# A change to a kernel

A Trainium2 kernel in raw Bass. Each change is traced through the code before it is run; then its result is given, and at the end why.

## The inputs

From the reference program:

~~~python
kernel_name = 'mk_seq_postln_d1_jaxref_r4_e8e2b7'
~~~

The reference program's inputs, by name, type and shape:

~~~text
L0_attn_x: float32 [8, 512, 256]
L0_attn_Wk: float32 [256, 256]
L0_attn_Wq: float32 [256, 256]
L0_attn_Wv: float32 [256, 256]
L0_attn_Wo: float32 [256, 256]
L0_attn_bo: float32 [256]
L0_attn_kln_g: float32 [16]
L0_attn_kln_b: float32 [16]
L0_attn_qln_g: float32 [16]
L0_attn_qln_b: float32 [16]
L0_ffn_router_w: float32 [8, 256]
L0_ffn_router_b: float32 [8]
L0_ffn_temperature: float32 [1]
L0_ffn_wg: float32 [8, 256, 512]
L0_ffn_wp: float32 [8, 256, 512]
L0_ffn_wo: float32 [8, 512, 256]
~~~

## The kernel

This version passes the check below. Parts that the changes do not touch are left out, as marked.

~~~python
from contextlib import ExitStack
import concourse.bass as bass
from concourse import mybir
P = 128
NB, T, EMB = 8, 512, 256
H, D = 16, 16
E, FF, K = 8, 512, 2
TT = T // P
NT = NB * TT
EC = EMB // P
FC = FF // P
HH = H // 2
# ... lines 13 to 17 left out
SLOT_TILES = NB * T * K // P + E
SLOTS = SLOT_TILES * P
HOTS = 8
# ... lines 21 to 24 left out
AX = mybir.AxisListType.X
# ... lines 26 to 29 left out
U32 = mybir.dt.uint32
MAXB = 6
# ... lines 32 to 35 left out
STB = 3
def at_least(engine, semaphore, value):
    if not isinstance(value, int) or value > 0:
        engine.wait_ge(semaphore, value)
# ... lines 40 to 57 left out
        self.engine, self.semaphore, self.count = engine, semaphore, count
# ... lines 59 to 62 left out
def layer(nc, x, Wk, Wq, Wv, Wo, bo, kln_g, kln_b, qln_g, qln_b, router_w, router_b,
# ... lines 64 to 67 left out
    x1_tiles = x1_dram.rearrange("(b t p) e -> b p t e", b=NB, p=P)
    ys_dram = nc.dram_tensor("ys_dram", [NB * T * K + SLOTS, EMB], F32, kind="Internal").ap()
    with ExitStack() as ctx:
        def sb(name, shape, dt=F32, where=ctx):
            return where.enter_context(nc.sbuf_tensor(name, shape, dt))
        def bank(name, shape=(P, 512), dt=F32, where=ctx):
            return where.enter_context(nc.psum_tensor(name, list(shape), dt))
# ... lines 75 to 82 stand in the diff
        ident_b = sb("ident_b", [P, P], BF16)
        ones = sb("ones", [P, P])
        ones_b = sb("ones_b", [P, P], BF16)
        before_b = sb("before_b", [P, P], BF16)
        mask_ij = sb("mask_ij", [P, P], BF16)
        mask_ji = sb("mask_ji", [P, P], BF16)
        eps_col = sb("eps_col", [P, 1])
# ... lines 90 to 123 left out
        headsT = a("headsT", [P, 2, T])
        y_stats = a("y_stats", [P, TT, 6])
        y_mv = a("y_mv", [P, TT, 2])
        yn = [a(f"yn{i}", [P, TT]) for i in range(5)]
        y_rstd = a("y_rstd", [P, TT])
        x1T = headsT
# ... lines 130 to 141 stand in the diff
        col_diag = f("col_diag", [NB * E, NB * E])
        gates = f("gates", [P, NT, E])
        best = f("best", [P, NT, 8])
        best_at = f("best_at", [P, NT, 8], U32)
        best_atf = f("best_atf", [P, NT, K])
        expert_iota = f("expert_iota", [P, E])
        chosen = [f(f"chosen{k}", [P, NT, E]) for k in range(K)]
        chosen_b = f("chosen_b", [P, NT, E], BF16)
        counts = f("counts", [P, NT, E])
        scan = [f(f"scan{i}", [P, NT, E]) for i in range(2)]
        n_tiles_i = f("n_tiles_i", [P, E], I32)
        n_tiles_j = f("n_tiles_j", [P, E], I32)
# ... lines 154 to 159 stand in the diff
        slot_i = f("slot_i", [P, K, NT], I32)
# ... lines 161 to 167 stand in the diff
        unfilled_row = f("unfilled_row", [P, SLOT_TILES])
        unfilled = f("unfilled", [P, SLOT_TILES])
        send_to = f("send_to", [P, SLOT_TILES], U32)
        token_of = f("token_of", [P, SLOT_TILES], U32)
        top_sum = f("top_sum", [P, NT])
        top_gate = f("top_gate", [P, NT, K])
        tile_iota = f("tile_iota", [P, SLOT_TILES])
# ... lines 175 to 200 stand in the diff
        pv_bank = bank("pv_bank", where=psum_a)
        prep_bank = [bank(f"prep_bank{i}", where=psum_a) for i in range(PREPB)]
        out_bank = bank("out_bank", where=psum_a)
        other_bank = st_bank + [pv_bank]
        g_bank, p_bank, h_bank, y_bank = other_bank
        x_bank = prep_bank[0]
# ... lines 207 to 212 left out
        experts_loaded = sem("experts_loaded")
# ... lines 214 to 255 left out
        iotas_ready = sem("iotas_ready")
        x1_loaded = sem("x1_loaded")
        tile_equal = sem("tile_equal")
        tile_coded = sem("tile_coded")
        row_hot_v = sem("row_hot_v")
        row_apart = sem("row_apart")
# ... lines 262 to 265 left out
        x_at_ready = sem("x_at_ready")
        y_at_ready = sem("y_at_ready")
        slots_ready = sem("slots_ready")
        tiles_ready = sem("tiles_ready")
# ... lines 270 to 275 stand in the diff
        hid_ready = sem("hid_ready")
        hid_turned = sem("hid_turned")
        hidT_ready = sem("hidT_ready")
        yo_full = sem("yo_full")
# ... lines 280 to 407 left out
        def note_maxima(b, half, p, some=range(MAXB)):
# ... lines 409 to 441 left out
        def out_done(engine, step, after=1):
            engine.wait_ge(out_taken, step[0] + after)
        def prep_done(engine, step):
            _, k, uses = step
            engine.wait_ge(prep_taken[k], uses + 1)
        def row_hots(engine, i, op):
            some = slice(i * HOTS, (i + 1) * HOTS)
            rows = slot_row[:, :, :].rearrange("p k t -> p (k t)")[:, some]
            return engine.tensor_tensor(row_hot[:, some, :], rows.unsqueeze(2).broadcast_to([P, HOTS, P]),
                                        row_iota[:, :].unsqueeze(1).broadcast_to([P, HOTS, P]), op)
        def scale_shift(engine, s, gained, shifted, u):
            v = normed[:, :, s * P:(s + 1) * P].rearrange("p t (h d) -> p t h d", d=D)
            engine.tensor_tensor(v, v, gains[:, s:s + 1, :].unsqueeze(2).broadcast_to([P, TT, HH, D]),
                                 ALU.mult).then_inc(gained, 1)
            engine.wait_ge(gained, u + 1)
            engine.tensor_tensor(v, v, shifts[:, s:s + 1, :].unsqueeze(2).broadcast_to([P, TT, HH, D]),
                                 ALU.add).then_inc(shifted, 1)
        block = ctx.enter_context(nc.Block())
        @block.sync
        def _(sp):
            for i, w in enumerate((Wq, Wk, Wv, Wo)):
                sp.dma_start(w_rows[:, i, :, :], w.rearrange("(c p) e -> p c e", p=P)).then_inc(inputs_loaded, 16)
            sp.dma_start(x_in[:, :, :], x_tiles[0]).then_inc(x_loaded, 16)
            sp.dma_start(rw_rows[:, :], router_w).then_inc(inputs_loaded, 16)
            rows = ((gains[:, 0, :], qln_g), (gains[:, 1, :], kln_g), (shifts[:, 0, :], qln_b),
                    (shifts[:, 1, :], kln_b), (bo_row[:, :], bo), (rb_row[:, :], router_b))
            for to, row in rows:
                sp.dma_start(to, row.partition_broadcast(P)).then_inc(inputs_loaded, 16)
            sp.dma_start(temp_col[:, :], temperature.partition_broadcast(P)).then_inc(inputs_loaded, 16)
            sp.dma_start(x_res[:, :, :], x_tiles[0]).then_inc(res_loaded, 16)
            def load_x(b):
                sp.wait_ge(prep_full, prep("x", b.after(-1), 0, EC - 1)[0] + 1)
# ... lines 474 to 479 left out
            def save_x1(b):
                sp.wait_ge(x1_ready, TT * (b.at + 1))
                sp.dma_start(x1_tiles[bass.ds(b.at, 1)].rearrange("o p t e -> (o p) t e"), x1).then_inc(
                    x1_saved, 16)
            load_x(Batch(1))
            with sp.Fori(1, NB - 1) as at:
                load_x(Batch(at, 2).after(1))
                load_residual(Batch(at, 2))
                save_x1(Batch(at, 2).after(-1))
            load_residual(Batch(NB - 1))
            save_x1(Batch(NB - 2))
# ... lines 491 to 500 stand in the diff
            for par in range(2):
                sp.wait_ge(yo_sent[par], 16 * (SLOT_TILES // 2))
            y_rows = ys_dram[0:NB * T * K, :].rearrange("(t p k) e -> t p k e", p=P, k=K)
            def load_two(g, half):
                for j in range(4):
                    n = half * 4 + j
                    if g is not None:
                        sp.wait_ge(comb_b, 4 * (g - 2) + j + 1)
# ... lines 509 to 511 left out
            def store(g, half):
                for j in range(4):
                    n = half * 4 + j
                    sp.wait_ge(comb_ready, 4 * g + j + 1)
                    sp.dma_start(out_tiles[bass.ds(4 * g + j, 1)].rearrange("o p e -> (o p) e"),
                                 scaled_z[n][:, :]).then_inc(stored[n], 16)
# ... lines 518 to 525 left out
            for n in range(8):
                sp.wait_ge(stored[n], 16 * (GROUPS // 2))
        @block.gpsimd
        def _(pool):
# ... lines 530 to 537 left out
            pool.affine_select(out=ident[:, :], in_=ident[:, :], compare_op=ALU.not_equal, fill=1.0, base=0,
                               pattern=[[-1, P]], channel_multiplier=1).then_inc(consts_ready, 1)
            pool.affine_select(out=mask_ij[:, :], in_=mask_ij[:, :], compare_op=ALU.is_ge, fill=MASKED, base=0,
                               pattern=[[-1, P]], channel_multiplier=1).then_inc(consts_ready, 1)
            pool.affine_select(out=mask_ji[:, :], in_=mask_ji[:, :], compare_op=ALU.is_ge, fill=MASKED, base=0,
                               pattern=[[1, P]], channel_multiplier=-1).then_inc(consts_ready, 1)
            pool.affine_select(out=before_b[:, :], in_=ones_b[:, :], compare_op=ALU.is_gt, fill=0.0, base=0,
                               pattern=[[1, P]], channel_multiplier=-1).then_inc(consts_ready, 1)
# ... lines 546 to 554 left out
            def project(b, half):
# ... lines 556 to 559 left out
                pool.tensor_tensor(squares[:, :, :], raw[:, :, :], raw[:, :, :], ALU.mult).then_inc(squares_ready, 1)
# ... lines 561 to 565 left out
            def heads_of(b, half, g):
                if half == 1 and g == 0:
                    pool.wait_ge(res_loaded, 16 * (b.at + 1))
                    pool.tensor_tensor(x_res, x_res, bo_row[:, :].unsqueeze(1).broadcast_to([P, TT, EMB]),
                                       ALU.add).then_inc(res_ready, 1)
            pool.wait_ge(w_ready, 3)
# ... lines 572 to 577 stand in the diff
                      allow_small_or_imprecise_dtypes=True).then_inc(iotas_ready, 1)
            pool.iota(row_iota[:, :], [[1, P]], base=0, channel_multiplier=0,
                      allow_small_or_imprecise_dtypes=True).then_inc(iotas_ready, 1)
# ... lines 581 to 592 stand in the diff
                pool.wait_ge(x_at_ready, t + 1)
                pool.sem_inc(send_passed, 1)
                at_least(pool, xg_turned, t - 3)
                pool.sem_inc(send_passed, 1)
                pool.indirect_dma_start(xg[k][:, :], None, x1_dram,
                                        bass.IndirectOffsetOnAxis(x_at[k][:, 0:1], 0)).then_inc(xg_loaded[k], 16)
            def send(t, par, n):
                at_least(pool, yo_sent[par], 16 * n)
                pool.tensor_copy(y_at[par][:, :], send_to[:, bass.ds(t, 1)]).then_inc(y_at_ready, 1)
# ... lines 602 to 605 left out
                pool.indirect_dma_start(ys_dram, bass.IndirectOffsetOnAxis(y_at[par][:, 0:1], 0),
                                        y_out[par][:, :], None).then_inc(yo_sent[par], 16)
# ... lines 608 to 620 left out
        def _(act):
            act.preload_act_table_set("natural_log_exp_and_others")
            def take_x(b):
                for c in range(EC):
                    n, k, _ = prep("x", b, 0, c)
                    act.wait_ge(prep_full, n + 1)
                    act.copy(xT[:, c, :], prep_bank[k][:, :]).then_inc(prep_taken[k], 1)
            def project(b, half):
                u = 2 * b.at + half
                at_least(act, normed_ready, u)
                for i in range(TT // 2):
                    n, k, _ = prep("project", b, half, i)
                    act.wait_ge(prep_full, n + 1)
                    act.copy(raw[:, 2 * i:2 * i + 2, :], prep_bank[k][:, :].rearrange("p (t n) -> p t n", t=2)).then_inc(
                        prep_taken[k], 1)
            def project_v(b, half):
                n, k, _ = prep("v", b, half, 0)
# ... lines 638 to 647 left out
            def split(b, half):
                act.wait_ge(high_ready, 2 * b.at + half + 1)
                act.copy(stack[half][:, :, 0, :, 48:64], stack[half][:, :, 0, :, 0:D].bitcast(F32)).then_inc(
                    again_ready, 1)
                act.copy(stack[half][:, :, 1, :, 16:32], stack[half][:, :, 1, :, 0:D].bitcast(F32)).then_inc(
                    again_ready, 1)
            def turn(b, half, p):
                for kind, to in (("k", kT), ("q", qT)):
                    n, k, _ = prep(kind, b, half, p)
                    act.wait_ge(prep_full, n + 1)
                    act.copy(to[half][:, p, :], prep_bank[k][:, :]).then_inc(prep_taken[k], 1)
            def with_maxima(b, half, p):
                act.wait_ge(out_full, outs("q", b, half, p)[0] + 1)
                act.copy(qT[half][:, p, :], out_bank[:, :]).then_inc(out_taken, 1)
# ... lines 662 to 675 left out
            def more_values(b, half, p, ahead, beside):
                if ahead:
                    weigh(*ahead, LATE)
                if p % 2 == 1:
                    act.wait_ge(pv_done, PAIRS * (2 * b.at + half) + p + 1)
                    act.copy(sumsT[:, :], pv_bank[:, :]).then_inc(sumsT_ready, 1)
            def join(b, half):
                act.wait_ge(out_full, outs("join", b, half, 0)[0] + 1)
                act.copy(headsT[:, half, :], out_bank[:, :]).then_inc(out_taken, 1)
# ... lines 685 to 689 left out
            def turn_x1(b, c):
                act.wait_ge(out_full, outs("x1", b, 1, c)[0] + 1)
                act.copy(x1T[:, c, :], out_bank[:, :]).then_inc(out_taken, 1)
# ... lines 693 to 696 left out
            for i in range(ITERS):
# ... lines 698 to 703 left out
                act.activation(col_exps[:, :], other_bank[0][0:NB * E, :], ACT.Exp, bias=col_nmax[:, :],
                               accum_out=col_sum[:, :]).then_inc(route_a, 1)
                act.wait_ge(route_a, 4 * i + 3)
                act.activation(col_ln[:, :], col_sum[:, :], ACT.Ln).then_inc(route_a, 1)
# ... lines 708 to 713 stand in the diff
                act.activation(row_hot[:, some, :], row_hot[:, some, :], ACT.Square).then_inc(row_apart2, 1)
                act.wait_ge(row_apart2, i + 1)
                act.activation(row_hot[:, some, :], row_hot[:, some, :], ACT.Relu, bias=ones[:, 0:1],
# ... lines 717 to 724 stand in the diff
            def hidden(t, par):
                act.wait_ge(hid_turned, t + 1)
                act.copy(hidT[par][:, :, :], h_bank[:, :].rearrange("p (c n) -> p c n", c=FC)).then_inc(
                    hidT_ready, 1)
# ... lines 729 to 740 left out
            def seed(g, half):
                act.wait_ge(comb_mv, 4 * (g + 1))
                act.activation(zn[half][0][:, :], z_mv[half][:, :, 1], ACT.Ln, bias=eps4_col[:, :]).then_inc(comb_ln, 1)
                act.wait_ge(comb_ln, g + 1)
                act.activation(zn[half][1][:, :], zn[half][0][:, :], ACT.Exp, scale=-0.5).then_inc(comb_seed, 1)
            def scaled(g, half, i):
                act.wait_ge(comb_scale, g + 1)
                for j in range(4):
                    at_least(act, stored[half * 4 + j], 16 * i)
                    act.activation(scaled_z[half * 4 + j][:, :], acc[half * 4 + j][:, :], ACT.Identity,
                                   bias=z_shift[half][:, j:j + 1], scale=z_rstd[half][:, j:j + 1]).then_inc(comb_ready, 1)
# ... lines 752 to 765 left out
        def _(dve):
            def rsqrt_newton(seed, half_v, t2, t3, to, var, scale, chain, count, ready, at, eps=EPS):
                dve.tensor_scalar(half_v, var, -0.5 * scale, -0.5 * eps, ALU.mult, ALU.add).then_inc(chain, 1)
                dve.wait_ge(ready, at)
                dve.wait_ge(chain, count + 1)
                dve.tensor_tensor(t2, half_v, seed, ALU.mult).then_inc(chain, 1)
                dve.wait_ge(chain, count + 2)
                dve.tensor_tensor(t3, t2, seed, ALU.mult).then_inc(chain, 1)
                dve.wait_ge(chain, count + 3)
                dve.scalar_tensor_tensor(out=to, in0=t3, scalar=1.5, in1=seed, op0=ALU.add,
                                         op1=ALU.mult).then_inc(chain, 1)
                dve.wait_ge(chain, count + 4)
            dve.wait_ge(inputs_loaded, 16 * 12)
            dve.tensor_scalar(gains[:, :, :], gains[:, :, :], QK_SCALE, None, ALU.mult).then_inc(w_ready, 1)
            dve.tensor_scalar(shifts[:, :, :], shifts[:, :, :], QK_SCALE, None, ALU.mult).then_inc(w_ready, 1)
# ... lines 781 to 793 left out
            dve.tensor_copy(rwT[:, :, :], out_bank[:, 0:EC * E].rearrange("p (c e) -> p c e", c=EC)).then_inc(
                w_copied, 1)
            dve.wait_ge(w_copied, 9)
            for i in range(2):
                for c in range(EC):
                    dve.tensor_reduce(w_mean[:, i, c, :], w_qkvT[:, c, :, i, :].rearrange(
                        "p h (g d) -> p h g d", d=D), AX, ALU.add).then_inc(w_mean_done, 1)
# ... lines 801 to 837 left out
            def maxima(b, half, p, some=range(MAXB)):
                u = 2 * b.at + half
                h0 = 2 * p
                for i in some:
                    n, k, _ = prep("max", b, half, MAXB * p + i)
# ... lines 843 to 852 left out
                high = stack[half][:, :, 0, h0:h0 + 2, 32]
# ... lines 854 to 863 left out
            def heads_of(b, half, g):
# ... lines 865 to 868 left out
                dve.tensor_tensor(heads[:, :, g * 4 * D:(g + 1) * 4 * D].rearrange("p t (h d) -> p t h d", h=4),
                                  o[:, :, :, 0:D], recip[:, :, :].unsqueeze(3).broadcast_to([P, TT, 4, D]),
                                  ALU.mult).then_inc(out_taken, 1)
            def project_out(b, i):
# ... lines 873 to 875 left out
                dve.tensor_tensor(y[:, 2 * i:2 * i + 2, :], out_bank[:, :].rearrange("p (t e) -> p t e", t=2),
                                  x_res[:, 2 * i:2 * i + 2, :], ALU.add).then_inc(out_taken, 1)
# ... lines 878 to 886 left out
            def norm_x1(b):
# ... lines 888 to 891 left out
                for t in range(TT):
                    dve.tensor_scalar(x1[:, t, :], y[:, t, :], y_mv[:, t, 0:1], y_rstd[:, t:t + 1], ALU.subtract,
                                      ALU.mult).then_inc(x1_ready, 1)
            def route_logits(b):
                dve.wait_ge(out_full, outs("logits", b, 1, 0)[0] + 1)
                dve.tensor_tensor(logits[:, :, bass.ds(b.at, 1), :].rearrange("p t o e -> p (t o) e"),
                                  out_bank[:, 0:TT * E].rearrange("p (t e) -> p t e", e=E),
                                  rb_row[:, :].unsqueeze(1).broadcast_to([P, TT, E]), ALU.add).then_inc(
# ... lines 900 to 905 left out
            dve.tensor_scalar(lg, lg, inv_temp[:, 0:1], None, ALU.mult).then_inc(route_v, 1)
            for i in range(ITERS):
                dve.wait_ge(route_v, routed(i, 0))
                dve.tensor_reduce(row_a[:, :], lg, AX, ALU.max).then_inc(rows_max, 1)
                dve.wait_ge(rows_max, i + 1)
                dve.tensor_tensor(lg, lg, row_a[:, :].unsqueeze(2).broadcast_to([P, NT, E]), ALU.subtract).then_inc(
                    route_v, 1)
                dve.wait_ge(route_a, 4 * i + 1)
                dve.tensor_reduce(row_a[:, :], exps[:, :, :], AX, ALU.add).then_inc(route_v, 1)
                dve.wait_ge(route_a, 4 * i + 2)
                dve.tensor_tensor(lg, lg, row_b[:, :].unsqueeze(2).broadcast_to([P, NT, E]), ALU.subtract).then_inc(
                    route_v, 1)
                dve.wait_ge(route_p, 2 * i + 1)
                dve.tensor_reduce(col_nmax[:, :], other_bank[0][0:NB * E, :], AX, ALU.max, negate=True).then_inc(
                    route_v, 1)
                dve.wait_ge(route_a, 4 * i + 4)
                dve.tensor_tensor(col_lse[:, :], col_ln[:, :], col_nmax[:, :], ALU.subtract).then_inc(route_v, 1)
                dve.wait_ge(route_v, routed(i, 5))
                dve.tensor_scalar(col_diag[:, :], ident[0:NB * E, 0:NB * E], col_lse[:, 0:1], None,
                                  ALU.mult).then_inc(route_v, 1)
# ... lines 926 to 928 left out
                dve.tensor_tensor(logits[:, :, :, :], logits[:, :, :, :], cols, ALU.subtract).then_inc(route_v, 1)
            done = routed(ITERS, 0)
            dve.wait_ge(route_a, 4 * ITERS + 1)
            link = Chain(dve, route_v, done)
            link(dve.tensor_reduce(row_a[:, :], gates[:, :, :], AX, ALU.add))
            link(dve.tensor_scalar(row_a[:, :], row_a[:, :], 1e-8, None, ALU.add))
            link(dve.reciprocal(row_b[:, :], row_a[:, :]))
            link(dve.tensor_tensor(gates[:, :, :], gates[:, :, :], row_b[:, :].unsqueeze(2).broadcast_to([P, NT, E]),
                                   ALU.mult))
            for t in range(NT):
                last = dve.max(best[:, t, :], gates[:, t, :])
            link(last)
            for t in range(NT):
# ... lines 942 to 948 stand in the diff
            dve.tensor_tensor(chosen_b[:, :, :], chosen[0][:, :, :], chosen[1][:, :, :], ALU.add).then_inc(choice_ready, 1)
            dve.wait_ge(route_p, 2 * ITERS + 1)
            link(dve.tensor_copy(counts[:, :, :], other_bank[3][:, 0:NT * E].rearrange("p (t e) -> p t e", e=E)))
            src, step, n = counts, 1, 0
            while step < NT:
                dst = scan[n % 2]
                link(dve.tensor_copy(dst[:, 0:step, :], src[:, 0:step, :]))
# ... lines 956 to 978 left out
            for k in range(K):
                link(dve.tensor_tensor(slot_of[k][:, :, :], slot_all[:, :, :], chosen[k][:, :, :], ALU.mult))
                link(dve.tensor_reduce(slot_f[:, k, :], slot_of[k][:, :, :], AX, ALU.add))
            link(dve.tensor_copy(slot_i[:, :, :], slot_f[:, :, :]))
            link(dve.tensor_scalar(slot_tile_i[:, :, :], slot_i[:, :, :], 7, None, ALU.arith_shift_right))
            link(dve.tensor_copy(slot_tile[:, :, :], slot_tile_i[:, :, :]))
            dve.scalar_tensor_tensor(out=slot_row[:, :, :], in0=slot_tile[:, :, :], scalar=-float(P),
                                     in1=slot_f[:, :, :], op0=ALU.mult, op1=ALU.add).then_inc(slots_ready, 1)
# ... lines 987 to 1006 stand in the diff
            dve.tensor_tensor(send_to[:, :], unfilled[:, :], code_row[:, :], ALU.add).then_inc(lists_ready, 1)
            link(dve.tensor_tensor(top_sum[:, :], best[:, :, 0], best[:, :, 1], ALU.add))
            link(dve.tensor_scalar(top_sum[:, :], top_sum[:, :], 1e-8, None, ALU.add))
            link(dve.reciprocal(top_sum[:, :], top_sum[:, :]))
            link(dve.tensor_scalar(top_sum[:, :], top_sum[:, :], 0.5, None, ALU.mult))
            link(dve.tensor_tensor(top_gate[:, :, :].rearrange("p (b t) k -> p t b k", b=NB),
                                   best[:, :, 0:K].rearrange("p (t b) k -> p t b k", b=NB),
                                   top_sum[:, :].rearrange("p (t b) -> p t b", b=NB).unsqueeze(3).broadcast_to(
                                       [P, TT, NB, K]), ALU.mult))
            def hidden(t, par):
                dve.wait_ge(relu_ready, t + 1)
                dve.wait_ge(p_full, t + 1)
                dve.tensor_tensor(hid[par][:, :], gate_act[par][:, :], p_bank[:, :], ALU.mult).then_inc(hid_ready, 1)
            def result(i, k):
                t, par = 4 * i + k, k % 2
# ... lines 1022 to 1033 stand in the diff
            four_tiles(SLOT_TILES // 4 - 1, True)
            def add_four(i, half):
                g = 2 * i + half
                for j in range(4):
                    n = half * 4 + j
                    dve.wait_ge(yt_loaded[n], 16 * (i + 1))
                    at_least(dve, comb_ready, 4 * (g - 2) + j + 1)
                    dve.scalar_tensor_tensor(out=acc[n][:, :], in0=y_two[n][:, 0, :],
                                             scalar=top_gate[:, bass.ds(4 * g + j, 1), 0],
                                             in1=x1_all[:, bass.ds(4 * g + j, 1), :].rearrange("p o e -> p (o e)"),
                                             op0=ALU.mult, op1=ALU.add).then_inc(comb_a, 1)
                for j in range(4):
                    n = half * 4 + j
                    dve.wait_ge(comb_a, 4 * g + j + 1)
                    dve.scalar_tensor_tensor(out=acc[n][:, :], in0=y_two[n][:, 1, :],
                                             scalar=top_gate[:, bass.ds(4 * g + j, 1), 1], in1=acc[n][:, :],
                                             op0=ALU.mult, op1=ALU.add).then_inc(comb_b, 1)
                for j in range(4):
                    dve.wait_ge(comb_b, 4 * g + j + 1)
                    dve.bn_stats(z_stats[:, j, :], acc[half * 4 + j][:, :]).then_inc(comb_stats, 1)
                dve.wait_ge(comb_stats, 4 * (g + 1))
                dve.sem_inc(wait_passed, 1)
                for j in range(4):
                    dve.bn_aggr(z_mv[half][:, j, :], z_stats[:, j, :]).then_inc(comb_mv, 1)
            def scale_four(g, half):
# ... lines 1059 to 1061 left out
                dve.scalar_tensor_tensor(out=z_shift[half][:, :], in0=z_mv[half][:, :, 0], scalar=-1.0,
                                         in1=z_rstd[half][:, :], op0=ALU.mult, op1=ALU.mult).then_inc(comb_scale, 1)
            dve.wait_ge(x1_loaded, 16 * NB)
# ... lines 1065 to 1074 left out
        def _(pe):
# ... lines 1076 to 1087 left out
            def free_prep(kind, b, half, i):
                _, k, uses = prep(kind, b, half, i)
# ... lines 1090 to 1100 left out
            def take_x(b):
                pe.wait_ge(x_loaded, 16 * (b.at + 1))
                for c in range(EC):
                    to = free_prep("x", b, 0, c)
# ... lines 1105 to 1107 left out
            def project(b, half):
# ... lines 1109 to 1111 left out
                for i in range(TT // 2):
                    to = free_prep("project", b, half, i)
# ... lines 1114 to 1120 left out
            def project_v(b, half):
                to = free_prep("v", b, half, 0)
# ... lines 1123 to 1134 left out
            def row_maxima(b, half, p, i):
                to = free_prep("max", b, half, MAXB * p + i)
# ... lines 1137 to 1155 left out
            def score(b, half, p, i):
# ... lines 1157 to 1159 left out
                to = st_bank[i % STB]
# ... lines 1161 to 1171 left out
            def value(b, half, p, j):
# ... lines 1173 to 1176 left out
                for h in range(2):
                    i, c = PLACE[h, j]
                    rows = slice((2 * p + h) % 4 * VW, ((2 * p + h) % 4 + 1) * VW)
                    last = pe.matmul(pv_bank[rows, j * P:T], v_aug[half][:, j, 2 * p + h, :],
                                     probsT[p % 2][:, i, c:c + (TT - j) * P], start=j == 0, stop=j == TT - 1,
                                     skip_group_check=True)
# ... lines 1183 to 1217 left out
            def heads_of(b, half, g):
                pe.wait_ge(sumsT_ready, 2 * (2 * b.at + half) + g + 1)
                to = free_out("heads", b, half, g)
# ... lines 1221 to 1223 left out
            def join(b, half):
                to = free_out("join", b, half, 0)
# ... lines 1226 to 1228 left out
            def project_out(b, i):
                to = free_out("y", b, 1, i)
# ... lines 1231 to 1236 left out
            def turn_x1(b, c):
                pe.wait_ge(x1_ready, TT * (b.at + 1))
                to = free_out("x1", b, 1, c)
# ... lines 1240 to 1242 left out
            def route_logits(b):
                to = free_out("logits", b, 1, 0)
# ... lines 1245 to 1262 left out
            pe.matmul(other_bank[2][:, 0:NT * E], before_b[:, :], chosen_b[:, :, :].rearrange("p t e -> p (t e)"),
                      start=True, stop=True)
            pe.matmul(other_bank[3][:, 0:NT * E], ones_b[:, :], chosen_b[:, :, :].rearrange("p t e -> p (t e)"),
                      start=True, stop=True).then_inc(route_p, 1)
# ... lines 1267 to 1297 stand in the diff
                pe.wait_ge(hid_ready, t + 1)
                at_least(pe, hidT_ready, t)
                for c in range(FC):
                    last = pe.transpose(h_bank[:, c * P:(c + 1) * P], hid[k % 2][:, c * P:(c + 1) * P], ident[:, :])
# ... lines 1302 to 1312 left out
            def four_tiles(i, last=False):
                for k in range(4):
                    turn_h(i, k)
                    if not (last and k == 3):
                        up(i, k + 1)
                    if not (last and k >= 2):
                        turn_x(i, k + 2)
# ... lines 1320 to 1326 stand in the diff
            four_tiles(0)
            with pe.Fori(1, SLOT_TILES // 4 - 1) as i:
                four_tiles(i)
            four_tiles(SLOT_TILES // 4 - 1, True)
# ... lines 1331 to 1347 left out
~~~

## The check

Each version is built for the chip and then run in the instruction-level simulator with its race detector on. The run must end, and the outputs must be finite and agree with the reference within bounds. A version can fail by a data race, a semaphore race, a deadlock, NaN or inf, wrong values, a read of memory that it has not written, or a refusal by the build. The simulator fills memory that was never written with NaN and refuses most reads of bytes that still belong to an earlier tile.

## Change 1, to the kernel above

~~~diff
--- before.py
+++ after.py
@@ -75,8 +75,7 @@
         def sem(name):
             return ctx.enter_context(nc.semaphore(name))
         experts = sb("experts", [P, 2, E * EC * FF])
-        wg_sb = experts[:, 0, :].rearrange("p (e n) -> p e n", e=E)
-        wp_sb = experts[:, 1, :].rearrange("p (e n) -> p e n", e=E)
+        w_high = experts[:, :, :].rearrange("p s (e n) -> p s e n", e=E).bitcast(F32R)
         flat = experts[:, :, :].rearrange("p a n -> p (a n)")
         w_rows = flat[:, 2 * E * EC * FF - 8 * EMB:].rearrange("p (i c e) -> p i c e", i=4, c=2)
         ident = sb("ident", [P, P])
@@ -130,12 +129,11 @@
         att_mem.close()
         ffn_mem = ExitStack()
         f = lambda name, shape, dt=F32: sb(name, shape, dt, ffn_mem)
+        w_low = f("w_low", [P, 2, E, EC * FF], BF16)
         wo_sb = f("wo_sb", [P, E, FC * EMB])
         row_a = f("row_a", [P, NT])
         row_b = f("row_b", [P, NT])
-        exps = f("exps", [P, NT, E])
         col_nmax = f("col_nmax", [NB * E, 1])
-        col_exps = f("col_exps", [NB * E, T])
         col_sum = f("col_sum", [NB * E, 1])
         col_ln = f("col_ln", [NB * E, 1])
         col_lse = f("col_lse", [NB * E, 1])
@@ -154,6 +152,9 @@
         n_tiles = f("n_tiles", [P, E])
         escan = [f(f"escan{i}", [P, E]) for i in range(2)]
         first_slot = f("first_slot", [P, E])
+        with ExitStack() as sinkhorn_mem:
+            exps = sb("exps", [P, NT, E], where=sinkhorn_mem)
+            col_exps = sb("col_exps", [NB * E, T], where=sinkhorn_mem)
         slot_all = f("slot_all", [P, NT, E])
         slot_of = [f(f"slot_of{k}", [P, NT, E]) for k in range(K)]
         slot_f = f("slot_f", [P, K, NT])
@@ -161,7 +162,8 @@
         slot_tile_i = f("slot_tile_i", [P, K, NT], I32)
         slot_tile = f("slot_tile", [P, K, NT])
         slot_row = f("slot_row", [P, K, NT])
-        code = f("code", [P, K, NT])
+        code_parts = f("code_parts", [P, 2, K, NT])
+        code_sum = f("code_sum", [P, SLOT_TILES])
         row_iota = f("row_iota", [P, P])
         code_row = f("code_row", [P, SLOT_TILES])
         code_row_i = f("code_row_i", [P, SLOT_TILES], I32)
@@ -175,26 +177,30 @@
         past = f("past", [1, SLOT_TILES, E])
         tile_ef = f("tile_ef", [1, SLOT_TILES])
         tile_e = f("tile_e", [1, SLOT_TILES], I32)
+        with ExitStack() as list_mem:
+            row_hot = sb("row_hot", [P, K * NT, P], BF16, where=list_mem)
+            tile_code = sb("tile_code", [P, K * NT, 2, SLOT_TILES], BF16, where=list_mem)
+            tile_hot = [sb(f"tile_hot{i}", [P, HOTS, SLOT_TILES], where=list_mem) for i in range(2)]
+            w_raw = [sb(f"w_raw{i}", [P, 2, EC * FF], where=list_mem) for i in range(2)]
+        x1_all = f("x1_all", [P, NT, EMB])
+        y_two = [flat[:, i * K * EMB:(i + 1) * K * EMB].rearrange("p (k e) -> p k e", k=K) for i in range(8)]
+        acc = [flat[:, (8 * K + i) * EMB:(8 * K + i + 1) * EMB] for i in range(8)]
+        scaled_z = [flat[:, (8 * K + 8 + i) * EMB:(8 * K + 9 + i) * EMB] for i in range(8)]
+        z_stats = f("z_stats", [P, 4, 6])
+        z_mv = [f(f"z_mv{i}", [P, 4, 2]) for i in range(2)]
+        zn = [[f(f"zn{i}_{n}", [P, 4]) for n in range(5)] for i in range(2)]
+        z_rstd = [f(f"z_rstd{i}", [P, 4]) for i in range(2)]
+        z_shift = [f(f"z_shift{i}", [P, 4]) for i in range(2)]
         xg = [f(f"xg{i}", [P, EMB]) for i in range(4)]
-        x_at = [f(f"x_at{i}", [P, 1], U32) for i in range(4)]
-        xgT = [f(f"xgT{i}", [P, EC, P]) for i in range(2)]
+        xgT = [f(f"xgT{i}", [P, EC, P], F32R) for i in range(2)]
+        xgT_low = [f(f"xgT_low{i}", [P, EC, P], F32R) for i in range(2)]
+        xgT_b = [f(f"xgT_b{i}", [P, EC, P], BF16) for i in range(2)]
         gate_act = [f(f"gate_act{i}", [P, FF]) for i in range(2)]
         hid = [f(f"hid{i}", [P, FF]) for i in range(2)]
         hidT = [f(f"hidT{i}", [P, FC, P]) for i in range(2)]
         y_out = [f(f"y_out{i}", [P, EMB]) for i in range(2)]
         y_at = [f(f"y_at{i}", [P, 1], U32) for i in range(2)]
-        with ExitStack() as list_mem:
-            row_hot = sb("row_hot", [P, K * NT, P], where=list_mem)
-            tile_code = sb("tile_code", [P, K * NT, SLOT_TILES], where=list_mem)
-        x1_all = f("x1_all", [P, NT, EMB])
-        y_two = [f(f"y_two{i}", [P, K, EMB]) for i in range(8)]
-        acc = [f(f"acc{i}", [P, EMB]) for i in range(8)]
-        scaled_z = [f(f"scaled_z{i}", [P, EMB]) for i in range(8)]
-        z_stats = f("z_stats", [P, 4, 6])
-        z_mv = [f(f"z_mv{i}", [P, 4, 2]) for i in range(2)]
-        zn = [[f(f"zn{i}_{n}", [P, 4]) for n in range(5)] for i in range(2)]
-        z_rstd = [f(f"z_rstd{i}", [P, 4]) for i in range(2)]
-        z_shift = [f(f"z_shift{i}", [P, 4]) for i in range(2)]
+        x_at = [f(f"x_at{i}", [P, 1], U32) for i in range(4)]
         ffn_mem.close()
         psum_a = ExitStack()
         st_bank = [bank(f"st_bank{i}", where=psum_a) for i in range(STB)]
@@ -270,6 +276,11 @@
         xg_loaded = [sem(f"xg_loaded{i}") for i in range(4)]
         xg_turned = sem("xg_turned")
         xgT_ready = sem("xgT_ready")
+        xgT_b_ready = sem("xgT_b_ready")
+        xgT_low_ready = sem("xgT_low_ready")
+        w_raw_loaded = [sem(f"w_raw_loaded{i}") for i in range(2)]
+        w_high_ready = sem("w_high_ready")
+        w_low_ready = sem("w_low_ready")
         g_full = sem("g_full")
         p_full = sem("p_full")
         relu_ready = sem("relu_ready")
@@ -491,10 +502,14 @@
             save_x1(Batch(NB - 1))
             sp.wait_ge(x1_saved, 16 * NB)
             sp.wait_ge(out_taken, len(out_steps))
-            for to, w, c in ((wg_sb, wg, EC), (wp_sb, wp, EC), (wo_sb, wo, FC)):
-                for e in range(E):
-                    sp.dma_start(to[:, e, :].rearrange("p (c n) -> p c n", c=c),
-                                 w[e].rearrange("(c p) n -> p c n", p=P)).then_inc(experts_loaded, 16)
+            for e in range(E):
+                if e >= 2:
+                    sp.wait_ge(w_low_ready, e - 1)
+                for i, w in enumerate((wg, wp)):
+                    sp.dma_start(w_raw[e % 2][:, i, :].rearrange("p (c n) -> p c n", c=EC),
+                                 w[e].rearrange("(c p) n -> p c n", p=P)).then_inc(w_raw_loaded[e % 2], 16)
+                sp.dma_start(wo_sb[:, e, :].rearrange("p (c n) -> p c n", c=FC),
+                             wo[e].rearrange("(c p) n -> p c n", p=P)).then_inc(experts_loaded, 16)
             sp.wait_ge(lists_ready, 1)
             for b in range(NB):
                 sp.dma_start(x1_all[:, b * TT:(b + 1) * TT, :], x1_tiles[b]).then_inc(x1_loaded, 16)
@@ -572,6 +587,11 @@
             attention(pool, Steps(project=project, norm=norm, heads=heads_of))
             pool.wait_ge(out_taken, len(out_steps))
             pool.wait_ge(x1_saved, 16 * NB)
+            def row_differences():
+                pool.wait_ge(iotas_ready, 8)
+                pool.wait_ge(slots_ready, 1)
+                for i in range(1, K * NT // HOTS, 2):
+                    row_hots(pool, i, ALU.subtract).then_inc(row_apart, 1)
             pool.iota(expert_iota[:, :], [[1, E]], base=0, channel_multiplier=0,
                       allow_small_or_imprecise_dtypes=True).then_inc(iotas_ready, 1)
             pool.iota(tile_iota[:, :], [[1, SLOT_TILES]], base=0, channel_multiplier=0,
@@ -581,12 +601,16 @@
             pool.iota(unfilled_row[:, :], [[P, SLOT_TILES]], base=NB * T * K, channel_multiplier=1,
                       allow_small_or_imprecise_dtypes=True).then_inc(iotas_ready, 1)
             for k in range(K):
-                pool.iota(code[:, k, :], [[K * P, TT], [K * T, NB]], base=k + 1, channel_multiplier=K,
+                pool.iota(code_parts[:, 0, k, :], [[K * P, TT], [K * T, NB]], base=0, channel_multiplier=0,
                           allow_small_or_imprecise_dtypes=True).then_inc(iotas_ready, 1)
-            pool.wait_ge(iotas_ready, 6)
-            pool.wait_ge(slots_ready, 1)
-            for i in range(1, K * NT // HOTS, 2):
-                row_hots(pool, i, ALU.subtract).then_inc(row_apart, 1)
+                pool.iota(code_parts[:, 1, k, :], [[0, NT]], base=k + 1, channel_multiplier=K,
+                          allow_small_or_imprecise_dtypes=True).then_inc(iotas_ready, 1)
+            for e in range(E):
+                if e == E // 2 + 1:
+                    row_differences()
+                pool.wait_ge(w_high_ready, e + 1)
+                pool.tensor_tensor(w_low[:, :, e, :], w_raw[e % 2][:, :, :], w_high[:, :, e, :].bitcast(F32),
+                                   ALU.subtract).then_inc(w_low_ready, 1)
             def gather(t, k, n):
                 at_least(pool, xg_loaded[k], 16 * n)
                 pool.tensor_copy(x_at[k][:, :], token_of[:, bass.ds(t, 1)]).then_inc(x_at_ready, 1)
@@ -708,6 +732,9 @@
             act.wait_ge(route_v, routed(ITERS, 0))
             act.activation(gates[:, :, :], logits[:, :, :, :].rearrange("p t b e -> p (t b) e"),
                            ACT.Exp).then_inc(route_a, 1)
+            for e in range(E):
+                act.wait_ge(w_raw_loaded[e % 2], 32 * (e // 2 + 1))
+                act.copy(w_high[:, :, e, :], w_raw[e % 2][:, :, :]).then_inc(w_high_ready, 1)
             for i in range(K * NT // HOTS // 2):
                 some = slice((2 * i + 1) * HOTS, (2 * i + 2) * HOTS)
                 act.wait_ge(row_apart, i + 1)
@@ -717,8 +744,9 @@
                                scale=-1.0).then_inc(row_hot_a, 1)
             def turned(t, par):
                 act.wait_ge(xg_turned, t + 1)
-                act.copy(xgT[par][:, :, :], x_bank[:, 0:EMB].rearrange("p (c n) -> p c n", c=EC)).then_inc(
-                    xgT_ready, 1)
+                x = x_bank[:, 0:EMB].rearrange("p (c n) -> p c n", c=EC)
+                act.copy(xgT[par][:, :, :], x).then_inc(xgT_ready, 1)
+                act.copy(xgT_b[par][:, :, :], x).then_inc(xgT_b_ready, 1)
             def gate(t, par):
                 act.wait_ge(g_full, t + 1)
                 act.activation(gate_act[par][:, :], g_bank[:, :], ACT.Relu).then_inc(relu_ready, 1)
@@ -942,7 +970,7 @@
                 last = dve.max_index(best_at[:, t, :], best[:, t, :], gates[:, t, :])
             link(last)
             link(dve.tensor_copy(best_atf[:, :, :], best_at[:, :, 0:K]))
-            dve.wait_ge(iotas_ready, 6)
+            dve.wait_ge(iotas_ready, 8)
             for k in range(K):
                 link(dve.tensor_tensor(chosen[k][:, :, :], best_atf[:, :, k:k + 1].broadcast_to([P, NT, E]),
                                        expert_iota[:, :].unsqueeze(1).broadcast_to([P, NT, E]), ALU.is_equal))
@@ -987,20 +1015,23 @@
             dve.wait_ge(slots_ready, 1)
             for i in range(K * NT // HOTS):
                 some = slice(i * HOTS, (i + 1) * HOTS)
-                flat_k = lambda m: m[:, :, :].rearrange("p k t -> p (k t)")[:, some].unsqueeze(2).broadcast_to(
-                    [P, HOTS, SLOT_TILES])
-                dve.tensor_tensor(tile_code[:, some, :], flat_k(slot_tile),
+                def spread(m):
+                    return m.rearrange("p k t -> p (k t)")[:, some].unsqueeze(2).broadcast_to([P, HOTS, SLOT_TILES])
+                hot = tile_hot[i % 2][:, :, :]
+                dve.tensor_tensor(hot, spread(slot_tile[:, :, :]),
                                   tile_iota[:, :].unsqueeze(1).broadcast_to([P, HOTS, SLOT_TILES]),
                                   ALU.is_equal).then_inc(tile_equal, 1)
                 if i % 2 == 0:
                     row_hots(dve, i, ALU.is_equal).then_inc(row_hot_v, 1)
                 dve.wait_ge(tile_equal, i + 1)
-                dve.tensor_tensor(tile_code[:, some, :], tile_code[:, some, :], flat_k(code),
-                                  ALU.mult).then_inc(tile_coded, 1)
+                for part in range(2):
+                    dve.tensor_tensor(tile_code[:, some, part, :], hot, spread(code_parts[:, part, :, :]),
+                                      ALU.mult).then_inc(tile_coded, 1)
             dve.wait_ge(slots_coded, 1)
-            code_of = other_bank[1][:, 0:SLOT_TILES]
-            dve.tensor_scalar(unfilled[:, :], code_of, 0.0, None, ALU.is_le)
-            link(dve.tensor_scalar(code_row[:, :], code_of, -1.0, 0.0, ALU.add, ALU.max))
+            link(dve.tensor_reduce(code_sum[:, :], other_bank[1][:, 0:2 * SLOT_TILES].rearrange(
+                "p (s t) -> p t s", s=2), AX, ALU.add))
+            dve.tensor_scalar(unfilled[:, :], code_sum[:, :], 0.0, None, ALU.is_le)
+            link(dve.tensor_scalar(code_row[:, :], code_sum[:, :], -1.0, 0.0, ALU.add, ALU.max))
             dve.tensor_copy(code_row_i[:, :], code_row[:, :])
             link(dve.tensor_tensor(unfilled[:, :], unfilled[:, :], unfilled_row[:, :], ALU.mult))
             link(dve.tensor_scalar(token_of[:, :].bitcast(I32), code_row_i[:, :], 1, None, ALU.arith_shift_right))
@@ -1022,12 +1053,20 @@
                 dve.wait_ge(yo_full, t + 1)
                 at_least(dve, yo_sent[par], 16 * (2 * i + k // 2))
                 dve.tensor_copy(y_out[par][:, :], y_bank[:, 0:EMB]).then_inc(yo_ready, 1)
+            def low_tokens(t, par):
+                dve.wait_ge(xgT_ready, t + 1)
+                dve.tensor_tensor(xgT_low[par][:, :, :], x_bank[:, 0:EMB].rearrange("p (c n) -> p c n", c=EC),
+                                  xgT[par][:, :, :].bitcast(F32), ALU.subtract).then_inc(xgT_low_ready, 1)
             def four_tiles(i, last=False):
                 for k in range(4):
                     if not (last and k == 3):
                         hidden(4 * i + k + 1, (k + 1) % 2)
+                    if not (last and k >= 2):
+                        low_tokens(4 * i + k + 2, k % 2)
                     result(i, k)
+            low_tokens(0, 0)
             hidden(0, 0)
+            low_tokens(1, 1)
             four_tiles(0)
             with dve.Fori(1, SLOT_TILES // 4 - 1) as i:
                 four_tiles(i)
@@ -1267,31 +1306,40 @@
             for n in range(K * NT):
                 i = n // HOTS
                 if n % HOTS == 0:
-                    pe.wait_ge(tile_coded, i + 1)
+                    pe.wait_ge(tile_coded, 2 * (i + 1))
                     if i % 2 == 0:
                         pe.wait_ge(row_hot_v, i // 2 + 1)
                     else:
                         pe.wait_ge(row_hot_a, i // 2 + 1)
-                last = pe.matmul(other_bank[1][:, 0:SLOT_TILES], row_hot[:, n, :], tile_code[:, n, :], start=n == 0,
+                last = pe.matmul(other_bank[1][:, 0:2 * SLOT_TILES], row_hot[:, n, :],
+                                 tile_code[:, n, :, :].rearrange("p s t -> p (s t)"), start=n == 0,
                                  stop=n == K * NT - 1)
             last.then_inc(slots_coded, 1)
             def turn_x(i, k):
                 t = 4 * i + k
                 pe.wait_ge(xg_loaded[k % 4], 16 * (i + k // 4 + 1))
-                at_least(pe, xgT_ready, t)
+                at_least(pe, xgT_b_ready, t)
+                at_least(pe, xgT_low_ready, t)
                 for c in range(EC):
                     last = pe.transpose(x_bank[:, c * P:(c + 1) * P], xg[k % 4][:, c * P:(c + 1) * P], ident[:, :])
                 last.then_inc(xg_turned, 1)
             def up(i, k):
                 t = 4 * i + k
                 e = pe.value_load(tile_e[0:1, bass.ds(t, 1)], min_val=0, max_val=E - 1)
-                pe.wait_ge(xgT_ready, t + 1)
+                pe.wait_ge(xgT_b_ready, t + 1)
+                pe.wait_ge(xgT_low_ready, t + 1)
                 at_least(pe, hid_ready, t)
-                for w, to, full in ((wg_sb, g_bank, g_full), (wp_sb, p_bank, p_full)):
+                for n, (to, full) in enumerate(((g_bank, g_full), (p_bank, p_full))):
                     for c in range(EC):
-                        last = pe.matmul(to[:, :], xgT[k % 2][:, c, :],
-                                         w[:, bass.ds(e, 1), c * FF:(c + 1) * FF].rearrange("p o n -> p (o n)"),
-                                         start=c == 0, stop=c == EC - 1)
+                        of_c = slice(c * FF, (c + 1) * FF)
+                        high = w_high[:, n, bass.ds(e, 1), of_c].rearrange("p o n -> p (o n)")
+                        low = w_low[:, n, bass.ds(e, 1), of_c].rearrange("p o n -> p (o n)")
+                        pe.matmul(to[:, :], xgT[k % 2][:, c, :], high, start=c == 0, stop=False,
+                                  skip_group_check=True)
+                        pe.matmul(to[:, :], xgT_low[k % 2][:, c, :], high, start=False, stop=False,
+                                  skip_group_check=True)
+                        last = pe.matmul(to[:, :], xgT_b[k % 2][:, c, :], low, start=False, stop=c == EC - 1,
+                                         skip_group_check=True)
                     last.then_inc(full, 1)
             def turn_h(i, k):
                 t = 4 * i + k
@@ -1320,7 +1368,8 @@
                     down(i, k)
             pe.wait_ge(tiles_ready, 1)
             pe.wait_ge(lists_ready, 1)
-            pe.wait_ge(experts_loaded, 16 * 3 * E)
+            pe.wait_ge(experts_loaded, 16 * E)
+            pe.wait_ge(w_low_ready, E)
             turn_x(0, 0)
             up(0, 0)
             turn_x(0, 1)
~~~

### Trace

1. Hunks in order.
- H1: `wg_sb`/`wp_sb` replaced by `w_high`, an F32R view of `experts`.
- H2: new `w_low` BF16 [P,2,E,EC*FF]; `exps`, `col_exps` leave `ffn_mem`.
- H3: `exps`, `col_exps` go into a closed scope `sinkhorn_mem`; `slot_all` and later tiles reuse those bytes.
- H4: `code` becomes `code_parts` [P,2,K,NT] plus `code_sum`.
- H5: `list_mem` moves earlier: `row_hot`, `tile_code` in BF16, new `tile_hot[2]`, `w_raw[2]`; `x1_all`, z tiles, `xg`, `xgT*`, `gate_act` follow it; `y_two`, `acc`, `scaled_z` become views of `flat`.
- H6: semaphores `xgT_b_ready`, `xgT_low_ready`, `w_raw_loaded[2]`, `w_high_ready`, `w_low_ready`.
- H7: SP loads wg/wp into `w_raw[e%2]`, wo into `wo_sb`.
- H8, H9: Pool `row_differences`, four code iotas, `w_low` subtraction.
- H10, H11: ACT copies into `w_high`; `turned` makes two copies of `x_bank`.
- H12, H13: DVE waits `iotas_ready` 8; `tile_hot`, two parts, `code_sum`.
- H14: DVE `low_tokens` reads `x_bank` and `xgT`.
- H15 to H17: PE code matmul of width 2*SLOT_TILES, new waits, three matmuls per chunk, new start waits.

2. Constants and space. NT = 32, SLOT_TILES = 8*512*2/128+8 = 72, K*NT/HOTS = 8. Bytes per partition: `experts` 2*8*1024*4 = 65536, `w_low` 32768, `wo_sb` 32768, sum 131072. `list_mem`: `row_hot` 16384, `tile_code` 64*2*72*2 = 18432, `tile_hot` 4608, `w_raw` 16384, sum 55808. Tiles after it: `x1_all` 32768, `xg` 4096, `xgT` 2048, `xgT_low` 2048, `xgT_b` 1024, `gate_act`, `hid`, `hidT` 12288, `y_out` 2048, about 56.9 K. Small routing tiles add about 18 K. The peak is near 206 K plus persistent tiles whose lines (90 to 123) are left out; the total cannot be formed against about 208 KiB (212992).

3. Counts. `iotas_ready`: four single iotas plus 2*K = 8; both waits say 8. `tile_coded` rises by 2 per i and PE waits `2 * (i + 1)`: 2, 4, ... 16. `experts_loaded` gets 8*16 = 128 and PE waits `16 * E`. Code values: part 0 is 256t + 1024b, at most 31*256, five significant bits; part 1 is 2p + k + 1, at most 256. Both are exact in BF16. The matmul width is 144 columns, inside one bank.

4. Weight pipeline. SP at e waits `w_low_ready >= e-1`, so for e = 2 it needs Pool's e = 0, the last reader of `w_raw[0]`; ACT's read of it is behind `w_high_ready`. ACT waits `w_raw_loaded[e%2]` 32, 32, 64, 64, ... 128. The loads of e+2 issue only after Pool e, which follows ACT's wait for e, so the count of 32 can only be met by e's two DMAs. Deadlock? Pool at e = 5 enters `row_differences` and waits `slots_ready`. DVE reaches it needing `route_a >= 4*ITERS+1`, given by ACT before its weight loop, and `iotas_ready` 8, given before Pool's loop. `slots_ready` therefore needs no weight. ACT e = 7 needs SP e = 7, which needs `w_low_ready >= 6`, Pool e = 5, which follows `row_differences`. ACT then serves `row_apart`. The chain has no cycle.

5. Does `tile_hot[i%2]` get overwritten under its readers? At i = 2 the `is_equal` writes `tile_hot[0]`, read by the two multiplies of i = 0. Before it DVE passed `wait_ge(tile_equal, 2)`, the completion of an instruction issued after those multiplies on a queue that the Trainium skill, page "PSUM — Partial Sum Buffer", calls strict FIFO. That separates them.

6. Aliases. `w_raw` sits at offset 39424 to 55808 of the list area; there the end of `xgT[1]`, `xgT_low`, `xgT_b`, `gate_act`, `hid`, `hidT`, `y_out` are laid. PE waits `w_low_ready >= E` before `turn_x(0, 0)`, and all those writers descend from `xg_turned`, `g_full` or later PE increments. `xg` starts near 33.3 K, over `tile_code` and `tile_hot`; Pool's gathers read `token_of`, and the wait before them is in lines left out. `x1_all` loads wait `lists_ready`, after `slots_coded`. `slot_all` over `exps`: DVE writes it after `route_a >= 4*ITERS+1`. `y_two`, `acc`, `scaled_z` lie in the first 32*256*4 = 32768 bytes of `experts`; SP loads `y_two` after all `yo_sent`, which follow the last `up`. These close.

7. `xgT`, `xgT_b`, `xgT_low` reuse. PE order: `turn_x(0)`, `up(0)`, `turn_x(1)`, then `turn_h(0)`, `up(1)`, `turn_x(2)`. ACT rewrites `xgT[0]` for t = 2 after `xg_turned >= 3`, and matmuls complete in program order, so `up(0)` is done. `turn_x(t)` waits `xgT_b_ready >= t` and `xgT_low_ready >= t`, so both readers of `x_bank` for t-1 are finished before the transposes. DVE issues `low_tokens` for t = 0, 1, then 4i+k+2 up to 71, 72 increments in all; the last `up` waits 72.

8. `x_bank` readers within one t. ACT, `turned(t)`:
`act.copy(xgT[par], x).then_inc(xgT_ready, 1)`
`act.copy(xgT_b[par], x).then_inc(xgT_b_ready, 1)`
DVE, `low_tokens(t)`:
`dve.wait_ge(xgT_ready, t + 1)` then `tensor_tensor(xgT_low[par], x_bank[:, 0:EMB]..., xgT[par]...)`.
Is the DVE read of `x_bank` ordered against the second ACT copy? For t = 0: the first copy completes, `xgT_ready` = 1, DVE is released. ACT's second copy has no wait and starts reading `x_bank[:, 0:256]` on all 128 partitions at the same moment. DVE waits on `xgT_ready` only, never on `xgT_b_ready`; ACT's second copy waits on nothing from DVE. The two instructions read the same bank and the same quadrants with no order between them, and at t = 0 DVE is already parked on this wait after the list work. The same holds for t = 1 through 71. The Trainium skill, page "PSUM — Partial Sum Buffer", states that ScalarE and VectorE touching one bank and quadrant at once raise a collision error, reads against reads included, and that colliding readers get wrong data. This is a PSUM bank conflict, present on the first trip.

9. Operands. `low_tokens` takes one PSUM input and one SBUF input, which is legal; the `code_sum` reduce has one PSUM input, and the two following ops now read SBUF after a `link`. Pool's subtraction touches SBUF only. Each `up` group starts with `start=c == 0` on its first matmul alone and accumulates six matmuls into one bank. On mixing F32R and BF16 matmuls in a group, or engines writing F32R outputs, the Trainium skill does not say; F32R writes appear already in `split` by its bitcast.

10. Weighing. Counts, aliases and the deadlock question close on printed lines. The space total cannot be formed, so a refusal by the build stays possible but is not shown. The one fault shown by the code is in step 8: ACT's copy into `xgT_b` and DVE's `low_tokens` read `x_bank` with no semaphore between them, first at t = 0, on every schedule unordered. The forecast is a failure as a PSUM bank conflict.

Verdict before the run: it fails with a data race (chance of passing: 22 in 100).

### Result

The version failed with a data race.

~~~text
PsumBankConflict: PSUM bank conflict (core 0): DVE READ(prep_bank0) and the earlier Activation READ(prep_bank0) both use PSUM bank 4, partitions 0-31, and nothing orders them: the earlier instruction is Activation instruction #815 and engine DVE is only synchronized with Activation instructions through #814.
Prior Instruction I-1689 : ACT TensorCopy out=[dt.bfloat16@xgT_b0_set:[[256, 128], [1, 256]]] in=[dt.float32@prep_bank0_set:[[512, 128], [1, 256]]]  update:S[xgT_b_ready]++1
Current Instruction I-3066 : DVE TensorTensor wait:S[xgT_ready]>=1 out=[dt.float32r@xgT_low0_set:[[256, 128], [1, 256]]] in=[dt.float32@prep_bank0_set:[[512, 128], [1, 256]], dt.float32@xgT0_set:[[256, 128], [1, 256]]] op=AluOpType.subtract  update:S[xgT_low_ready]++1
~~~

## Trying a fix

Step 8 found it: the DVE `TensorTensor` waits `S[xgT_ready]>=1`, reaching Activation #814, while #815, the copy into `xgT_b0`, still reads `prep_bank0`, bank 4. The repair can put that second reader before `low_tokens`; waiting for `xgT_b_ready` at `t + 1` does so for every tile.

~~~diff
--- before.py
+++ after.py
@@ -1056,4 +1056,5 @@
             def low_tokens(t, par):
                 dve.wait_ge(xgT_ready, t + 1)
+                dve.wait_ge(xgT_b_ready, t + 1)
                 dve.tensor_tensor(xgT_low[par][:, :, :], x_bank[:, 0:EMB].rearrange("p (c n) -> p c n", c=EC),
                                   xgT[par][:, :, :].bitcast(F32), ALU.subtract).then_inc(xgT_low_ready, 1)
~~~

Both ACT reads of `x_bank` now finish before DVE reads it, and `turn_x` already holds the next transposes behind `xgT_low_ready`, so later increments of `xgT_b_ready` come after this wait. The second copy follows the first without a wait on DVE, so no cycle is added, and no space is taken. What remains is a hidden fault: the mixed F32R and BF16 group's values, or an order in left-out lines. A pass is likely. Chance of passing: 85 in 100.

The patched version passed the check.

The pass confirms that waiting for ACT's last read of `x_bank` closes the conflict; the patched version was not run on a chip. The patch cures the fault with an order the bank needs. It gives up only the overlap of ACT's BF16 copy with DVE's subtraction, and undoes no part of the change. The forecast's doubts about hidden orders and the mixed group's values did not come true in this check.

## Why change 1 failed

The deciding rule comes from the Trainium skill, page "PSUM — Partial Sum Buffer": ScalarE and VectorE must not be on one bank and quadrant at once, reads against reads included. That page reports the error and wrong read data on trn2, so on a chip the two reads could do either whenever they overlap. Before the change, ACT's single copy was the only reader of `x_bank` here, and PE's wait for `xgT_ready` kept the next transposes behind it.

The trace in hindsight. Step 8 decided it, naming both instructions and the first trip. Two of the trace's counts are false, and neither bears on the verdict. Step 1 ends at H17, but the diff has 16 hunks. Step 2's "about 18 K" of small routing tiles is low: with `past`, `tile_ef` and `tile_e` they come to about 20.7 K, so the peak is near 208 K and not 206 K. The numbers 72, 55808, 39424, the `iotas_ready` 8 and the 72 `xgT_low_ready` increments recount.

Step 9 leaned on a guess, "F32R writes appear already in `split` by its bitcast"; the dtype of `stack` is not printed. Steps 2, 4 and 6 rested partly on left-out lines: the persistent tiles, DVE's path to `slots_ready`, and Pool's wait before `gather`. Step 10 therefore claimed too much in saying that aliases and the deadlock question close on printed lines.

The pass settles the open doubts for this check: the build accepted the space and the F32R and BF16 matmuls, and the patched version keeps those lines. The mixed-dtype group was not run on a chip.

To carry over. When a change adds a second engine reading a PSUM bank, check that each of its reads is ordered, one way or the other, against every access by another engine to the same bank and quadrant. A wait for the instruction that produces its SBUF input may leave a later read by that engine unordered, and ScalarE and VectorE reads of one bank and quadrant collide.
